# A change to a kernel

A Trainium2 kernel in raw Bass. Each change is traced through the code before it is run; then its result is given, and at the end why.

## The inputs

The reference program's inputs, by name, type and shape:

~~~text
x: float32 [16, 256, 256]
ctx_1024: float32 [16, 256, 256]
mask_BxS2_bk0: bool [16, 256]
mask_1x1xSxS2_ik0: int32 [1, 1, 256, 256]
g_xattn: float32 [4]
g_ffn: float32 [4]
L0_xattn_ln_x_g: float32 [256]
L0_xattn_ln_x_b: float32 [256]
L0_xattn_ln_l_g: float32 [256]
L0_xattn_ln_l_b: float32 [256]
L0_xattn_Wq: float32 [256, 1024]
L0_xattn_Wkv: float32 [256, 2048]
L0_xattn_Wout: float32 [1024, 256]
L0_xattn_ln_o_g: float32 [256]
L0_xattn_ln_o_b: float32 [256]
L0_ffn_Wq: float32 [256, 256]
L0_ffn_bq: float32 [256]
L0_ffn_Wk: float32 [256, 256]
L0_ffn_bk: float32 [256]
L0_ffn_Wv: float32 [256, 256]
L0_ffn_bv: float32 [256]
L0_ffn_Wp: float32 [256, 256]
L0_ffn_bp: float32 [256]
L0_ffn_Wr: float32 [15, 256]
L0_ffn_br: float32 [15]
L0_ffn_Ws: float32 [2, 256]
L0_ffn_bs: float32 [2]
L0_ffn_temperature: float32 [16, 1, 1]
L0_ffn_query_embedding: float32 [16, 1, 16]
L1_xattn_W_out: float32 [256, 256]
L1_xattn_b_out: float32 [256]
L1_ffn_gate_w: float32 [256, 32]
L1_ffn_shared_gate_w: float32 [256, 512]
L1_ffn_shared_up_w: float32 [256, 512]
L1_ffn_shared_down_w: float32 [512, 256]
L1_ffn_routed_gate_w: float32 [32, 256, 512]
L1_ffn_routed_up_w: float32 [32, 256, 512]
L1_ffn_routed_down_w: float32 [32, 512, 256]
L2_xattn_w_sim: float32 [768]
L2_xattn_b_sim: float32 [1]
L2_xattn_W_qv: float32 [1024, 256]
L2_xattn_b_qv: float32 [256]
L2_ffn_Win: float32 [256, 64]
L2_ffn_bin_: float32 [64]
L2_ffn_W1: float32 [64, 16]
L2_ffn_b1: float32 [64, 16]
L2_ffn_W2: float32 [64, 16]
L2_ffn_b2: float32 [64]
L2_ffn_Wout: float32 [64, 256]
L2_ffn_bout: float32 [256]
L3_xattn_w_out: float32 [256, 256]
L3_xattn_b_out: float32 [256]
L3_ffn_router_w: float32 [32, 256]
L3_ffn_router_bias: float32 [32]
L3_ffn_gate_w: float32 [32, 128, 256]
L3_ffn_up_w: float32 [32, 128, 256]
L3_ffn_down_w: float32 [32, 256, 128]
L3_ffn_sgate_w: float32 [512, 256]
L3_ffn_sup_w: float32 [512, 256]
L3_ffn_sdown_w: float32 [256, 512]
~~~

## The kernel

This version passes the check below. Parts that the changes do not touch are left out, as marked.

~~~python
from contextlib import ExitStack
import concourse.bass as bass
from concourse import mybir
P = 128
F32 = mybir.dt.float32
BF16 = mybir.dt.bfloat16
F16 = mybir.dt.float16
I32 = mybir.dt.int32
U32 = mybir.dt.uint32
U8 = mybir.dt.uint8
ALU = mybir.AluOpType
ACT = mybir.ActivationFunctionType
AX = mybir.AxisListType
# ... lines 14 to 31 left out
    def taken(self, name):
        return self.taken_sem[self.slot(name)]
# ... lines 34 to 46 left out
def chain(eng, sem, asked=None, given=None):
    def link(ins):
        link.made += 1
        ins.then_inc(sem, 1)
        eng.wait_ge(sem, link.made)
    link.made = 0
    link.asked, link.root_asked, link.root_given = 0, asked, given
# ... lines 54 to 57 left out
def build(nc, a, out, B, stages):
    T = 2 * B
    D = 256
    C = D // P
    top = ExitStack()
    with top:
        def sb(ctx, name, shape, dt=F32):
            return ctx.enter_context(nc.sbuf_tensor(name, shape, dt))
        def sem(ctx, name):
            made = ctx.enter_context(nc.semaphore(name))
# ... lines 68 to 70 left out
        ident = sb(top, "ident", [P, P])
# ... lines 72 to 76 left out
        acc = top.enter_context(nc.psum_tensor("acc", [P, ACCS, 512], F32))
        e_iota = sb(top, "e_iota", [P, EXPERTS])
        ones = sb(top, "ones", [P, P], BF16)
        earlier = sb(top, "earlier", [P, P], BF16)
# ... lines 81 to 127 left out
        def route_logits(dve, link, r, bank, bank_taken, count):
# ... lines 129 to 131 left out
            else:
                dve.tensor_tensor(r.logits[:], lg, r.bias[:].unsqueeze(1).to_broadcast([P, 2, EXPERTS]), ALU.add).then_inc(bank_taken, 1)
# ... lines 134 to 170 left out
        def on(b):
            return 0 <= b < B
# ... lines 173 to 177 left out
        if "A" in stages:
            with ExitStack() as ph:
# ... lines 180 to 212 left out
                x_t = sb(ph, "a_x_t", [P, C, 256])
# ... lines 214 to 260 left out
                with Stage() as ctx:
# ... lines 262 to 287 left out
                    made = sem(ctx, "a_made")
# ... lines 289 to 373 left out
                    def _(pool):
# ... lines 375 to 382 left out
                        pool.memset(ident[:], 0.0).then_inc(made, 1)
                        pool.wait_ge(made, 1)
                        pool.affine_select(out=ident[:], in_=ident[:], compare_op=ALU.not_equal, fill=1.0, base=0,
                                           pattern=[[-1, P]], channel_multiplier=1).then_inc(made, 1)
                        pool.memset(minus_half[:], -0.5).then_inc(made, 1)
                        for i in range(2):
                            pool.memset(neg_keys[i][:], 0.0).then_inc(made, 1)
                        pool.memset(ones[:], 1.0).then_inc(made, 1)
                        pool.wait_ge(made, 6)
                        pool.affine_select(out=earlier[:], in_=ones[:], compare_op=ALU.is_gt, fill=0.0, base=0,
                                           pattern=[[1, P]], channel_multiplier=-1).then_inc(made, 1)
                        pool.iota(e_iota[:], [[1, EXPERTS]], base=0, channel_multiplier=0, allow_small_or_imprecise_dtypes=True).then_inc(made, 1)
                        pool.memset(q_pad[:], 0.0).then_inc(made, 1)
                        pool.memset(v_pad[:], 1.0).then_inc(made, 1)
# ... lines 397 to 418 left out
                    def _(pe):
# ... lines 420 to 708 left out
                        pe.wait_ge(made, 2)
                        for i in range(-1, B + 2):
                            if i == 1:
                                pe.wait_ge(loaded, 16 * len(loads))
                                pe.wait_ge(made, 10)
# ... lines 714 to 749 left out
                    def _(act):
# ... lines 751 to 758 left out
                        def exps(w, u, t):
                            for j in range(2):
                                wr.wait_taken(act, ("S", w, u, t, j))
                            for j in range(2):
                                h = 2 * u + j
                                ins = act.activation(wide_p[:, h % 4, t, :], wide_p[:, h % 4, t, :], ACT.Exp, scale=-1.0,
                                                     bias=row_min[:, h, t:t + 1], accum_out=row_sum[:, t, h:h + 1])
# ... lines 766 to 817 left out
                        def gate_weights(b):
                            act.wait_ge(gate_logits, b + 1)
                            for t in range(2):
                                act.activation(small[:, t, 32:47], small[:, t, 0:15], ACT.Exp, bias=small[:, t, 28:29],
                                               accum_out=small[:, t, 48:49])
                                act.activation(small[:, t, 50:53], small[:, t, 17:20], ACT.Exp, bias=small[:, t, 28:29],
                                               accum_out=small[:, t, 53:54])
                                ins = act.activation(small[:, t, 54:56], small[:, t, 15:17], ACT.Exp, bias=small[:, t, 29:30],
                                                     accum_out=small[:, t, 56:57])
# ... lines 827 to 830 left out
                        def beside(i, p):
                            f, c0 = i - 1, i - 2
                            if on(c0):
# ... lines 834 to 844 left out
                                if p == 22:
                                    act.wait_ge(e_topped, c0 + 1)
                                    act.activation(rb.score[:, 0, :], rb.top[:, :, 0], ACT.Exp, scale=-1.0).then_inc(e_scored, 1)
# ... lines 848 to 880 left out
                        act.activation(temp[:, 2, :], temp[:, 1, :], ACT.Exp).then_inc(stepped, 1)
# ... lines 882 to 920 left out
                    def _(dve):
# ... lines 922 to 948 left out
                        def invert_sums(w, u, t):
                            dve.wait_ge(weights_ready, 2 * (PAIRS * w + u) + t + 1)
                            dve.reciprocal(w_inv[:, t, 2 * u:2 * u + 2], row_sum[:, t, 2 * u:2 * u + 2]).then_inc(inverted, 1)
# ... lines 952 to 974 left out
                        def f_queries_in(b):
# ... lines 976 to 981 left out
                            dve.tensor_reduce(base[:].rearrange("p (t h) -> p t h", t=2),
                                              sq[:].rearrange("p t (h n) -> p t h n", n=HD), AX.X, ALU.add).then_inc(asked["q"], 1)
                        def f_keys_in(b):
                            nr.wait_full(dve, ("fk", b))
                            dve.tensor_tensor(k_t[:], nslot(("fk", b)).rearrange("p (g n) -> p g n", g=4),
                                              fk_bias[:].unsqueeze(2).to_broadcast([P, 4, 256]), ALU.add).then_inc(nr.taken(("fk", b)), 1)
# ... lines 988 to 1006 left out
                        def maxima(k, b, g):
                            for i in (2 * g, 2 * g + 1):
# ... lines 1009 to 1011 left out
                                dve.tensor_reduce(q_pad[:, :, 2 * i:2 * i + 2, HD].rearrange("p t h -> p h t"), s, AX.X,
                                                  ALU.max, negate=True).then_inc(nr.taken(name), 1)
# ... lines 1014 to 1022 left out
                        def gate_in(b):
                            vr.wait_full(dve, ("gate", b))
                            dve.tensor_tensor(small[:, :, 0:17], vbank[:, 0:34].rearrange("p (t n) -> p t n", t=2),
                                              rs_bias[:].unsqueeze(1).to_broadcast([P, 2, 17]), ALU.add).then_inc(vr.taken(("gate", b)), 1)
# ... lines 1027 to 1065 left out
                        def beside(i, p):
# ... lines 1067 to 1149 left out
                            if on(w):
# ... lines 1151 to 1155 left out
                                if p == 26:
                                    if w == 0:
                                        dve.wait_ge(mask_loaded, 16)
                                        dve.wait_ge(made, 5)
# ... lines 1160 to 1187 left out
                        def constants():
                            dve.wait_ge(loaded, 16 * len(loads))
                            dve.wait_ge(gated, 1)
                            dve.wait_ge(made, 10)
# ... lines 1192 to 1233 left out
        def expert_layer(r, HW, gate, w_experts, first, early, finish):
# ... lines 1235 to 1242 left out
            with ExitStack() as ph:
# ... lines 1244 to 1284 left out
                with Stage() as ctx:
# ... lines 1286 to 1468 left out
                    def _(dve):
# ... lines 1470 to 1491 left out
                        def experts_of_blocks():
                            link(dve.tensor_tensor(passed[:], padded[:, 1, :].unsqueeze(1).to_broadcast([P, 2, E]),
                                                   starts[:].unsqueeze(2).to_broadcast([P, 2, E]), ALU.is_le))
                            link(dve.tensor_reduce(blockf[:], passed[:], AX.X, ALU.add))
# ... lines 1496 to 1576 left out
        if "C" in stages:
            with ExitStack() as ph:
# ... lines 1579 to 1588 left out
                w_fold = sb(ph, "c_w_fold", [P, C, D])
                d_t = sb(ph, "c_d_t", [P, C, 256])
                qs_t = sb(ph, "c_qs_t", [P, C, 256])
# ... lines 1592 to 1614 stand in the diff
                ident_bf = sb(ph, "c_ident_bf", [P, P], BF16)
                inv = sb(ph, "c_inv", [P, 2, HEADS])
                x_inv = sb(ph, "c_x_inv", [P, 2])
                heads = sb(ph, "c_heads", [P, 2, 256])
                heads_t = sb(ph, "c_heads_t", [P, C, 256])
                x_t = sb(ph, "c_x_t", [P, C, 256])
# ... lines 1621 to 1653 left out
                for b in range(B):
                    x_order += [(n, b) for n in ("cD", "cN", "simc", "sim", "best", "AT", "hq", "bcol", "hbar", "qv")]
# ... lines 1656 to 1658 left out
                with Stage() as ctx:
                    xr = Rotation(x_order, 2, [sem(ctx, f"c_x_full{i}") for i in range(2)], [sem(ctx, f"c_x_taken{i}") for i in range(2)])
                    fr = Rotation(f_order, 1, [sem(ctx, "c_f_full")], [sem(ctx, "c_f_taken")])
# ... lines 1662 to 1672 left out
                    x_best_max = sem(ctx, "c_x_best_max_ready")
                    x_soft = sem(ctx, "c_x_soft_ready")
# ... lines 1675 to 1689 left out
                    made = sem(ctx, "c_made")
# ... lines 1691 to 1697 left out
                        (wqv[:], a["L2_xattn_W_qv"].rearrange("(c p) n -> p c n", p=P)),
                        (rows[:, 0, :], every("L2_xattn_b_qv")), (rows[:, 1, :], every("L2_ffn_bout")),
                        (rows[:, 2, :], every("L3_xattn_b_out")),
# ... lines 1701 to 1711 stand in the diff
                    def xbank(name):
                        return ring[:, 2, 512 * xr.slot(name):512 * xr.slot(name) + 512]
                    def nslot(name):
                        return ring[:, nr.slot(name), :]
                    fbank, vbank = acc[:, 0, :], acc[:, 1, :]
# ... lines 1717 to 1748 left out
                    def _(pool):
# ... lines 1750 to 1752 left out
                        def gather(b):
                            for t in range(2):
                                pool.indirect_dma_start(out=yk[:, b % 2, t, :], out_offset=None, in_=rb.results,
# ... lines 1756 to 1762 stand in the diff
                        pool.tensor_copy(ident_bf[:], ident[:]).then_inc(made, 1)
                        for i in range(-4, B + 3):
                            if on(i + 2):
# ... lines 1766 to 1775 left out
                    def _(pe):
# ... lines 1777 to 1802 left out
                        def turn_mask():
                            pe.wait_ge(masked, 1)
                            nr.wait_room(pe, ("mask",))
                            for k in range(2):
                                for t in range(2):
                                    ins = pe.transpose(nslot(("mask",))[:, 256 * k + P * t:256 * k + P * t + P], neg_mask[:, t, k * P:(k + 1) * P], ident[:])
                            ins.then_inc(nr.full(("mask",)), 1)
                        def x_context(b):
                            pe.wait_ge(context_loaded[b % 3], 16 * (b // 3 + 1))
                            xr.wait_room(pe, ("cD", b))
                            for c in range(C):
                                for t in range(2):
                                    ins = pe.transpose(xbank(("cD", b))[:, 256 * c + P * t:256 * c + P * t + P], cb[b % 3][:, t, c * P:(c + 1) * P], ident[:])
                            ins.then_inc(xr.full(("cD", b)), 1)
                        def x_turn(b):
                            pe.wait_ge(x_normed, b + 1)
                            xr.wait_room(pe, ("cN", b))
                            for c in range(C):
                                for t in range(2):
                                    ins = pe.transpose(xbank(("cN", b))[:, 256 * c + P * t:256 * c + P * t + P], normed[:, t, c * P:(c + 1) * P], ident[:])
                            ins.then_inc(xr.full(("cN", b)), 1)
                        def x_row_sim(b):
                            xr.wait_taken(pe, ("cN", b))
                            xr.wait_room(pe, ("simc", b))
                            for t in range(2):
                                for c in range(C):
                                    ins = pe.matmul(xbank(("simc", b))[:, t:t + 1], feats[:, c, t * P:(t + 1) * P], sim_cols[:, 0, c:c + 1],
                                                    start=(c == 0), stop=(c == C - 1), skip_group_check=True)
                            ins.then_inc(xr.full(("simc", b)), 1)
                        def x_sim(b):
# ... lines 1833 to 1835 left out
                            for t in range(2):
                                for c in range(C):
                                    ins = pe.matmul(xbank(("sim", b))[:, 256 * t:256 * t + 256], qs_t[:, c, t * P:(t + 1) * P], d_t[:, c, :],
                                                    start=(c == 0), stop=(c == C - 1), skip_group_check=True)
                            ins.then_inc(xr.full(("sim", b)), 1)
                        def x_best(b):
# ... lines 1842 to 1848 stand in the diff
                            pe.wait_ge(x_divided, b + 1)
                            xr.wait_room(pe, ("AT", b))
                            for k in range(2):
                                for t in range(2):
                                    ins = pe.transpose(xbank(("AT", b))[:, 256 * k + P * t:256 * k + P * t + P], attn[:, t, k * P:(k + 1) * P], ident[:])
                            ins.then_inc(xr.full(("AT", b)), 1)
                        def x_hat(b):
                            xr.wait_taken(pe, ("AT", b))
                            xr.wait_room(pe, ("hq", b))
                            for c in range(C):
                                for k in range(2):
                                    ins = pe.matmul(xbank(("hq", b))[:, 256 * c:256 * c + 256], cb[b % 3][:, k, c * P:(c + 1) * P], attn_t[:, k, :],
                                                    start=(k == 0), stop=(k == 1), skip_group_check=True)
                            ins.then_inc(xr.full(("hq", b)), 1)
                        def x_columns(b):
# ... lines 1864 to 1870 stand in the diff
                            xr.wait_taken(pe, ("bcol", b))
                            xr.wait_room(pe, ("hbar", b))
                            for c in range(C):
                                for t in range(2):
                                    ins = pe.matmul(xbank(("hbar", b))[:, c:c + 1], normed[:, t, c * P:(c + 1) * P], cols[:, 8 + t:9 + t],
                                                    start=(t == 0), stop=(t == 1), skip_group_check=True)
                            ins.then_inc(xr.full(("hbar", b)), 1)
                        def x_project(b, t):
# ... lines 1879 to 1881 left out
                            for j in range(6):
                                ins = pe.matmul(xbank(("qv", b))[:, 256 * t:256 * t + 256], feats[:, j, t * P:(t + 1) * P],
# ... lines 1884 to 1886 left out
                        def f_turn(b):
                            pe.wait_ge(f_ready, b + 1)
                            fr.wait_room(pe, ("gT", b))
                            for c in range(C):
                                for t in range(2):
                                    ins = pe.transpose(fbank[:, 256 * c + P * t:256 * c + P * t + P], f_normed[:, t, c * P:(c + 1) * P], ident[:])
                            ins.then_inc(fr.full(("gT", b)), 1)
# ... lines 1894 to 1900 stand in the diff
                            for j in range(2):
                                n = 4 * j + i
                                ins = pe.matmul(fbank[:, 256 * j:256 * j + 256], bd1[:, n * P:(n + 1) * P], s_t[:],
                                                start=True, stop=True, skip_group_check=True)
                            ins.then_inc(fr.full(("h", b, i)), 1)
                        def f_out(b):
                            fr.wait_taken(pe, ("h", b, 3))
                            fr.wait_room(pe, ("g", b))
                            for i in range(4):
                                for j in range(2):
                                    ins = pe.matmul(fbank[32 * j:32 * j + 32, 0:256], bd2[:, 4 * j + i, 32 * j:32 * j + 32], h_t[:, 4 * j + i, :],
                                                    start=(i == 0), stop=(i == 3), skip_group_check=True)
                            ins.then_inc(fr.full(("g", b)), 1)
                        def f_project(b):
                            fr.wait_taken(pe, ("g", b))
                            for t in range(2):
                                ins = pe.matmul(fbank[:, 256 * t:256 * t + 256], g_t[:, t * P:(t + 1) * P], wo2[:], start=True, stop=True,
                                                skip_group_check=True)
                            ins.then_inc(fr.full(("fo", b)), 1)
                        def n_keys(b):
                            pe.wait_ge(n_values, b + 1)
                            nr.wait_room(pe, ("cT", b))
                            for g in range(4):
                                for t in range(2):
                                    ins = pe.transpose(nslot(("cT", b))[:, 256 * g + P * t:256 * g + P * t + P],
                                                       v_pad[b % 2][:, t, 4 * g:4 * g + 4, :].rearrange("p h s -> p (h s)"), ident[:])
                            ins.then_inc(nr.full(("cT", b)), 1)
                        def n_turn_queries(name):
                            nr.wait_room(pe, name)
                            for g in range(4):
                                for t in range(2):
                                    ins = pe.transpose(nslot(name)[:, 256 * g + P * t:256 * g + P * t + P],
                                                       q_pad[:, t, 4 * g:4 * g + 4, :].rearrange("p h s -> p (h s)"), ident[:])
# ... lines 1934 to 1945 left out
                        def n_by_key(b, g):
                            for i in (2 * g, 2 * g + 1):
                                nr.wait_room(pe, ("T", b, i))
                            for r in range(4):
                                n = 512 * (r % 2)
                                pe.matmul(nslot(("T", b, 2 * g + r // 2))[:, n:n + 512], ident_bf[:], neg_mask_t[:].rearrange("p k n -> p (k n)"),
                                          start=True, stop=False, skip_group_check=True)
                            for k in range(2):
                                for r in range(4):
                                    name = ("T", b, 2 * g + r // 2)
                                    n = 512 * (r % 2) + 256 * k
                                    ins = pe.matmul(nslot(name)[:, n:n + 256], k_t[b % 2][SLOT * r:SLOT * r + SLOT, g, k * P:(k + 1) * P],
                                                    q_t[SLOT * r:SLOT * r + SLOT, g, :], start=False, stop=True, skip_group_check=True)
                                    if k == 1 and r % 2 == 1:
                                        ins.then_inc(nr.full(name), 1)
                        def n_values_out(b, g):
                            name = ("av", b, g // 2)
                            if g % 2 == 0:
                                vr.wait_room(pe, name)
                            for i in (2 * g, 2 * g + 1):
                                nr.wait_taken(pe, ("T", b, i))
                            for k in range(2):
                                for r in range(4):
                                    ins = pe.matmul(vbank[SLOT * r:SLOT * r + SLOT, 256 * (g % 2):256 * (g % 2) + 256],
                                                    v_pad[b % 2][:, k, 4 * g + r, :], probs[:, (2 * g + r // 2) % 4, r % 2, k, :],
                                                    start=(k == 0), stop=(k == 1), skip_group_check=True)
                            if g == 0:
                                ins.then_inc(weights_used, 1)
                            elif g % 2 == 1:
                                ins.then_inc(vr.full(name), 1)
                        def n_turn_out(b):
                            nr.wait_room(pe, ("O", b))
                            vr.wait_taken(pe, ("av", b, 1))
                            for g in range(4):
                                for t in range(2):
                                    ins = pe.transpose(nslot(("O", b))[:, 512 * t + P * g:512 * t + P * g + P], o_t[:, g, t * P:(t + 1) * P], ident[:])
                            ins.then_inc(nr.full(("O", b)), 1)
                        def n_turn_heads(b):
                            nr.wait_taken(pe, ("O", b))
                            vr.wait_room(pe, ("HT", b))
                            for c in range(C):
                                for t in range(2):
                                    ins = pe.transpose(vbank[:, 256 * c + P * t:256 * c + P * t + P], heads[:, t, c * P:(c + 1) * P], ident[:])
                            ins.then_inc(vr.full(("HT", b)), 1)
                        def n_project(b):
                            vr.wait_taken(pe, ("HT", b))
                            for t in range(2):
                                for c in range(C):
                                    ins = pe.matmul(vbank[:, 256 * t:256 * t + 256], heads_t[:, c, t * P:(t + 1) * P], w3[:, c, :],
                                                    start=(c == 0), stop=(c == C - 1), skip_group_check=True)
                            ins.then_inc(vr.full(("cp", b)), 1)
                        def e_turn(b):
                            pe.wait_ge(e_ready, b + 1)
                            vr.wait_room(pe, ("eT", b))
                            for c in range(C):
                                for t in range(2):
                                    ins = pe.transpose(vbank[:, 256 * c + P * t:256 * c + P * t + P], x_e[:, t, c * P:(c + 1) * P], ident[:])
                            ins.then_inc(vr.full(("eT", b)), 1)
                        def e_logits(b):
                            vr.wait_taken(pe, ("eT", b))
                            fr.wait_room(pe, ("lg", b))
                            for t in range(2):
                                for c in range(C):
                                    ins = pe.matmul(fbank[:, EXPERTS * t:EXPERTS * t + EXPERTS], e_t[:, c, t * P:(t + 1) * P], rd.weights[:, c, :],
                                                    start=(c == 0), stop=(c == C - 1), skip_group_check=True)
                            ins.then_inc(fr.full(("lg", b)), 1)
                        def e_count(b):
                            pe.wait_ge(e_chosen, b + 1)
                            fr.wait_room(pe, ("rk", b))
                            route_count(pe, rd, b, fbank).then_inc(fr.full(("rk", b)), 1)
                        for i in range(-4, B + 3):
# ... lines 2017 to 2028 stand in the diff
                            if on(n - 1):
                                n_turn_out(n - 1)
                            if on(n - 2):
# ... lines 2032 to 2069 left out
                            if on(n):
                                nr.wait_taken(pe, ("Q2", n))
                                n_by_key(n, 0)
                            if on(x1):
                                x_row_sim(x1)
                            shared(i, 5)
                            if on(x1):
                                x_sim(x1)
# ... lines 2078 to 2106 stand in the diff
                                x_mean(x1)
                            shared(i, 13)
                            if on(f1):
                                f_hidden(f1, 2)
                            if on(n):
                                n_values_out(n, 3)
# ... lines 2113 to 2116 left out
                    def _(act):
# ... lines 2118 to 2122 left out
                        def e_exps(b):
                            act.wait_ge(e_topped, 2 * b + 2)
                            for t in range(2):
                                act.activation(rd.exps[:, t, 8:8 + EXPERTS], rd.logits[:, t, :], ACT.Exp, bias=rd.sums[:, 0, t:t + 1],
                                               accum_out=rd.sums[:, 1, t:t + 1])
                                ins = act.activation(rd.exps[:, t, 0:8], rd.top[:, t, :], ACT.Exp, bias=rd.sums[:, 0, t:t + 1])
# ... lines 2129 to 2131 left out
                        def x_context(b):
# ... lines 2133 to 2135 left out
                            act.activation(d_t[:], halves(xbank(("cD", b))), ACT.Copy).then_inc(xr.taken(("cD", b)), 1)
                        def x_turn(b):
                            xr.wait_full(act, ("cN", b))
                            act.activation(feats[:, 0:2, :], halves(xbank(("cN", b))), ACT.Copy).then_inc(xr.taken(("cN", b)), 1)
                        def x_exps(b):
                            act.wait_ge(x_max, b + 1)
                            for t in range(2):
                                ins = act.activation(attn[:, t, :], xbank(("sim", b))[:, 256 * t:256 * t + 256], ACT.Exp,
                                                     bias=cols[:, t:t + 1], accum_out=cols[:, 2 + t:3 + t])
# ... lines 2145 to 2152 stand in the diff
                        def x_hat(b):
                            xr.wait_full(act, ("hq", b))
                            act.activation(feats[:, 2:4, :], halves(xbank(("hq", b))), ACT.Copy).then_inc(xr.taken(("hq", b)), 1)
                        def x_columns(b):
                            xr.wait_full(act, ("bcol", b))
                            act.activation(cols[:, 8:10], xbank(("bcol", b))[:, 0:2], ACT.Copy).then_inc(xr.taken(("bcol", b)), 1)
                        def f_turn(b):
                            fr.wait_full(act, ("gT", b))
# ... lines 2161 to 2167 stand in the diff
                                n = 4 * j + i
                                ins = act.activation(h_t[:, n, :], fbank[:, 256 * j:256 * j + 256], ACT.Relu, bias=b1_cols[:, n:n + 1])
# ... lines 2170 to 2176 stand in the diff
                        def n_turn_queries(name):
                            nr.wait_full(act, name)
                            act.activation(q_t[:].rearrange("p g n -> p (g n)"), nslot(name), ACT.Copy).then_inc(nr.taken(name), 1)
                        def n_exps(b, i):
# ... lines 2181 to 2186 left out
                            act.activation(probs[:, i % 4, :, :, :].rearrange("p j k n -> p (j k n)"), nslot(name), ACT.Exp,
                                           scale=D ** -0.5).then_inc(nr.taken(name), 1)
                        def n_values_out(b, n):
                            vr.wait_full(act, ("av", b, n))
                            act.activation(o_t[:, 2 * n:2 * n + 2, :].rearrange("p g n -> p (g n)"), vbank, ACT.Copy).then_inc(vr.taken(("av", b, n)), 1)
# ... lines 2192 to 2203 left out
                        for i in range(-4, B + 3):
# ... lines 2205 to 2207 left out
                            if on(n - 1):
                                n_values_out(n - 1, 1)
# ... lines 2210 to 2250 left out
                            if on(n):
                                n_values_out(n, 0)
# ... lines 2253 to 2268 left out
                    def _(dve):
# ... lines 2270 to 2301 left out
                        def x_maxima(b):
                            xr.wait_full(dve, ("sim", b))
                            dve.tensor_reduce(cols[:, 0:2], xbank(("sim", b)).rearrange("p (t n) -> p t n", t=2), AX.X, ALU.max, negate=True)\
# ... lines 2305 to 2307 left out
                            dve.scalar_tensor_tensor(out=cols[:, 4:6], in0=xbank(("simc", b))[:, 0:2], scalar=b_sim[:, 0:1], in1=cols[:, 0:2],
                                                     op0=ALU.add, op1=ALU.subtract).then_inc(xr.taken(("simc", b)), 1)
                        def x_divide(b):
                            xr.wait_taken(dve, ("sim", b))
                            link(dve.reciprocal(x_inv[:], cols[:, 2:4]))
                            for t in range(2):
                                ins = dve.tensor_scalar(attn[:, t, :], attn[:, t, :], x_inv[:, t:t + 1], None, ALU.mult)
# ... lines 2315 to 2325 stand in the diff
                        def x_fold(b):
                            xr.wait_full(dve, ("hbar", b))
                            dve.tensor_copy(cols[:, 10:12], xbank(("hbar", b))[:, 0:2]).then_inc(xr.taken(("hbar", b)), 1)
                            xr.wait_taken(dve, ("hbar", b))
                            for c in range(C):
                                ins = dve.scalar_tensor_tensor(out=w_fold[:, c, :], in0=wqv[:, 6 + c, :], scalar=cols[:, 10 + c:11 + c],
                                                               in1=wqv[:, c, :], op0=ALU.mult, op1=ALU.add)
                            ins.then_inc(x_folded, 1)
                        def x_add(b):
                            xr.wait_full(dve, ("qv", b))
                            add_out(b, xbank(("qv", b)), gates[:, 2:3], xr.taken(("qv", b)))
                            xr.wait_taken(dve, ("qv", b))
                        def f_add(b):
                            fr.wait_full(dve, ("fo", b))
                            add_out(b, fbank, gates[:, 6:7], fr.taken(("fo", b)))
                            fr.wait_taken(dve, ("fo", b))
# ... lines 2342 to 2365 left out
                        def n_heads(b):
                            nr.wait_full(dve, ("O", b))
                            o = nslot(("O", b)).rearrange("p (t h n) -> p t h n", t=2, n=SLOT)
                            link(dve.reciprocal(inv[:], o[:, :, :, HD]))
                            for t in range(2):
                                ins = dve.tensor_tensor(heads[:, t, :].rearrange("p (h n) -> p h n", n=HD), o[:, t, :, 0:HD],
                                                        inv[:, t, :].unsqueeze(2).to_broadcast([P, HEADS, HD]), ALU.mult)
# ... lines 2373 to 2383 left out
                        def e_rank(b):
                            fr.wait_full(dve, ("rk", b))
                            route_rank(dve, link, rd, b, fbank, fr.taken(("rk", b)), fr.count(("rk", b)))
                        def e_logits(b):
                            if b >= 1:
                                dve.wait_ge(e_expped, b)
                            fr.wait_full(dve, ("lg", b))
                            route_logits(dve, link, rd, fbank, fr.taken(("lg", b)), fr.count(("lg", b)))
                        def e_shares(b):
                            dve.wait_ge(e_expped, b + 1)
                            link(dve.reciprocal(rd.sums[:, 2, :], rd.sums[:, 1, :]))
                            link(dve.tensor_tensor(rd.exps[:, :, 0:4], rd.exps[:, :, 0:4], rd.sums[:, 2, :].unsqueeze(2).to_broadcast([P, 2, 4]), ALU.mult))
                            link(dve.tensor_reduce(rd.sums[:, 3, :], rd.exps[:, :, 0:4], AX.X, ALU.add))
                            link(dve.tensor_scalar(rd.sums[:, 4, :], rd.sums[:, 3, :], 1e-12, None, ALU.max))
                            link(dve.reciprocal(rd.sums[:, 5, :], rd.sums[:, 4, :]))
                            link(dve.tensor_tensor(rd.shares[:, :, 2 * b:2 * b + 2].rearrange("p k t -> p t k"), rd.exps[:, :, 0:4],
                                                   rd.sums[:, 5, :].unsqueeze(2).to_broadcast([P, 2, 4]), ALU.mult))
# ... lines 2401 to 2437 left out
                        for i in range(-4, B + 3):
# ... lines 2439 to 2442 left out
                                x_apply(x1)
                            if i == -3:
                                constants()
# ... lines 2446 to 2452 stand in the diff
                                e_rank(n - 3)
                            if on(n - 2):
                                e_logits(n - 2)
# ... lines 2456 to 2504 left out
                            if on(n - 2):
                                route_choose(dve, link, rd, n - 2, e_topped, e_chosen)
                                dve.tensor_scalar(rd.sums[:, 0, :], rd.top[:, :, 0], -1.0, None, ALU.mult).then_inc(e_topped, 1)
        if "D" in stages:
            expert_layer(rd, 128, gates[:, 7:8], a["experts3"], 0, 2, True)
def lay_out(v):
    import numpy as np
    v = {k: np.asarray(x) for k, x in v.items()}
    d = {k: v[k] for k in ("x", "ctx_1024", "g_xattn", "g_ffn", "L0_xattn_Wq", "L0_xattn_Wkv", "L0_xattn_Wout",
                           "L0_xattn_ln_o_g", "L0_xattn_ln_o_b", "L0_ffn_bq", "L0_ffn_bv", "L0_ffn_bp",
                           "L0_ffn_br", "L0_ffn_bs", "L1_xattn_b_out", "L2_xattn_b_sim", "L2_xattn_W_qv", "L2_xattn_b_qv",
                           "L2_ffn_bout", "L2_ffn_Win", "L2_ffn_Wout", "L3_xattn_b_out", "L1_ffn_gate_w", "L3_ffn_router_bias")}
    def cols(x):
        return x.reshape(-1, P).T
    for n in ("ln_x_g", "ln_x_b", "ln_l_g", "ln_l_b"):
        d[n + "_cols"] = cols(v["L0_xattn_" + n])
# ... lines 2521 to 2534 left out
    d["sim_cols"] = np.concatenate([cols(v["L2_xattn_w_sim"][256 * i:256 * i + 256]) for i in range(3)], 1)
    d["in_col"] = np.stack([v["L2_ffn_bin_"], v["L2_ffn_b2"]], 1)
# ... lines 2537 to 2541 left out
    d["bd1"], d["bd2"] = w1.reshape(64, 1024), w2.reshape(1024, 64)
    d["b1_cols"] = cols(v["L2_ffn_b1"].reshape(-1))
    d["w3_t"] = v["L3_xattn_w_out"].T
# ... lines 2545 to 2568 left out
~~~

## The check

Each version is built for the chip and then run in the instruction-level simulator with its race detector on. The run must end, and the outputs must be finite and agree with the reference within bounds. A version can fail by a data race, a semaphore race, a deadlock, NaN or inf, wrong values, a read of memory that it has not written, or a refusal by the build. The simulator fills memory that was never written with NaN and refuses most reads of bytes that still belong to an earlier tile. The race detector takes semaphore waits and drains, with what follows from them, as order. Queue order serves between TensorE's matmuls and transposes, except in the row-tile case below; on another engine it does not order a compute instruction's write after an earlier compute instruction's read, whatever the distance. It also counts as data races, when nothing orders them, two engines on one PSUM bank and 32-partition quadrant, reads included; two matmuls from different row tiles of one tiling mode into one bank and quadrant; and two Pool instructions in which different Q7 cores both read or both write the same 16 partitions, the cores being counted from each operand's start partition. A wait on an engine's compute instruction covers its earlier compute instructions. Most reads of SBUF or PSUM bytes last written under another tensor's name are refused, padding included.

## Change 1, to the kernel above

~~~diff
--- before.py
+++ after.py
@@ -1592,23 +1592,23 @@
                 attn = sb(ph, "c_attn", [P, 2, 256])
                 attn_t = sb(ph, "c_attn_t", [P, 2, 256])
                 cols = sb(ph, "c_cols", [P, 16])
-                srow = sb(ph, "c_srow", [1, 2, 256])
-                sums = sb(ph, "c_sums", [1, 4])
-                one = sb(ph, "c_one", [1, 2])
+                srow = sb(ph, "c_srow", [P, 2, 256])
+                sums = sb(ph, "c_sums", [P, 4])
                 sim_cols = sb(ph, "c_sim_cols", [P, 3, C])
                 b_sim = sb(ph, "c_b_sim", [P, 1])
                 wqv = sb(ph, "c_wqv", [P, 8, D])
                 rows = sb(ph, "c_rows", [P, 3, D])
-                win = sb(ph, "c_win", [P, C, 64])
                 in_col = sb(ph, "c_in_col", [64, 2])
-                bd1 = sb(ph, "c_bd1", [64, 8 * P])
+                bd1 = sb(ph, "c_bd1", [P, 8 * P])
                 b1_cols = sb(ph, "c_b1_cols", [P, 8])
                 bd2 = sb(ph, "c_bd2", [P, 8, 64])
-                wo2 = sb(ph, "c_wo2", [64, D])
-                s_t = sb(ph, "c_s_t", [64, 256])
-                g_t = sb(ph, "c_g_t", [64, 256])
+                wo2 = sb(ph, "c_wo2", [P, D])
+                s_t = sb(ph, "c_s_t", [P, 256])
+                g_t = sb(ph, "c_g_t", [P, 256])
                 h_t = sb(ph, "c_h_t", [P, 8, 256])
-                w3 = sb(ph, "c_w3", [P, C, D])
+                win_w3 = sb(ph, "c_win_w3", [P, C * 64 + C * D])
+                win = win_w3[:, 0:C * 64].rearrange("p (c n) -> p c n", c=C)
+                w3 = win_w3[:, C * 64:].rearrange("p (c n) -> p c n", c=C)
                 mask_i = sb(ph, "c_mask_i", [P, 2, 256], I32)
                 neg_mask = sb(ph, "c_neg_mask", [P, 2, 256])
                 neg_mask_t = sb(ph, "c_neg_mask_t", [P, 2, 256], BF16)
@@ -1701,11 +1701,11 @@
                     ]
                     loads = [
                         (mask_i[:], a["mask_qk"].rearrange("(t p) k -> p t k", p=P)),
-                        (win[:], a["L2_ffn_Win"].rearrange("(c p) n -> p c n", p=P)),
-                        (in_col[:], a["in_col"]), (bd1[:], a["bd1"]), (b1_cols[:], a["b1_cols"]),
+                        (win, a["L2_ffn_Win"].rearrange("(c p) n -> p c n", p=P)),
+                        (in_col[:], a["in_col"]), (bd1[0:64, :], a["bd1"]), (b1_cols[:], a["b1_cols"]),
                         (bd2[:], a["bd2"].rearrange("(c p) n -> p c n", p=P)),
-                        (wo2[:], a["L2_ffn_Wout"]),
-                        (w3[:], a["w3_t"].rearrange("(c p) n -> p c n", p=P)),
+                        (wo2[0:64, :], a["L2_ffn_Wout"]),
+                        (w3, a["w3_t"].rearrange("(c p) n -> p c n", p=P)),
                         (rd.weights[:], a["route3"].rearrange("(c p) n -> p c n", p=P)),
                         (rd.bias[:], every("L3_ffn_router_bias")),
                     ]
@@ -1756,7 +1756,9 @@
                                                         in_offset=bass.IndirectOffsetOnAxis(ap=rb.slots[:, 0, 2 * b + t:2 * b + t + 1], axis=0))\
                                     .then_inc(y_gathered[b % 2], 16)
                         gather(0)
-                        pool.memset(one[:], 1.0).then_inc(made, 1)
+                        for half in (bd1, wo2, s_t, g_t):
+                            pool.memset(half[64:P, :], 0.0).then_inc(made, 1)
+                        pool.wait_ge(made, 4)
                         pool.memset(q_pad[:], 0.0).then_inc(made, 1)
                         for i in range(2):
                             pool.memset(v_pad[i][:], 1.0).then_inc(made, 1)
@@ -1842,7 +1844,7 @@
                             xr.wait_taken(pe, ("simc", b))
                             xr.wait_room(pe, ("best", b))
                             for t in range(2):
-                                ins = pe.matmul(xbank(("best", b))[0:1, P * t:P * t + P], cols[:, 4 + t:5 + t], ident[:], start=True, stop=True,
+                                ins = pe.matmul(xbank(("best", b))[:, P * t:P * t + P], cols[:, 4 + t:5 + t].to_broadcast([P, P]), ident[:], start=True, stop=True,
                                                 skip_group_check=True)
                             ins.then_inc(xr.full(("best", b)), 1)
                         def x_weights(b):
@@ -1864,7 +1866,7 @@
                             pe.wait_ge(x_soft, b + 1)
                             xr.wait_room(pe, ("bcol", b))
                             for t in range(2):
-                                ins = pe.matmul(xbank(("bcol", b))[:, t:t + 1], srow[0:1, 1, t * P:(t + 1) * P], one[0:1, 0:1], start=True, stop=True,
+                                ins = pe.matmul(xbank(("bcol", b))[:, t:t + 1], srow[:, 1, t * P:(t + 1) * P], ident[:, 0:1], start=True, stop=True,
                                                 skip_group_check=True)
                             ins.then_inc(xr.full(("bcol", b)), 1)
                         def x_mean(b):
@@ -1894,7 +1896,7 @@
                         def f_in(b):
                             fr.wait_taken(pe, ("gT", b))
                             for c in range(C):
-                                ins = pe.matmul(fbank[0:64, 0:256], win[:, c, :], x_t[:, c, :], start=(c == 0), stop=(c == C - 1))
+                                ins = pe.matmul(fbank[:, 0:256], win_w3[:, 64 * c:64 * c + P], x_t[:, c, :], start=(c == 0), stop=(c == C - 1))
                             ins.then_inc(fr.full(("s", b)), 1)
                         def f_hidden(b, i):
                             fr.wait_taken(pe, ("s", b) if i == 0 else ("h", b, i - 1))
@@ -2017,12 +2019,12 @@
                             n, f2, x2, f1, x1 = i, i + 1, i + 2, i + 2, i + 3
                             if i == -3:
                                 pe.wait_ge(x_loaded, 16 * len(x_loads))
-                                pe.wait_ge(made, 1)
                             if i == -2:
+                                pe.wait_ge(made, 4)
                                 pe.wait_ge(loaded, 16 * len(loads))
                                 turn_mask()
                             if i == -1:
-                                pe.wait_ge(made, 5)
+                                pe.wait_ge(made, 8)
                             if on(n):
                                 pe.wait_ge(n_queries, n + 1)
                                 n_turn_queries(("Q", n))
@@ -2078,29 +2080,29 @@
                             shared(i, 6)
                             if on(n):
                                 n_by_key(n, 1)
+                                n_values_out(n, 0)
                             if on(f1):
                                 f_turn(f1)
-                            if on(n):
-                                n_values_out(n, 0)
-                                n_by_key(n, 2)
                             if on(x1):
                                 x_best(x1)
+                            if on(n):
+                                n_by_key(n, 2)
+                                n_values_out(n, 1)
+                            if on(x1):
                                 x_weights(x1)
                             shared(i, 8)
                             if on(f1):
                                 f_in(f1)
                             shared(i, 9)
                             if on(n):
-                                n_values_out(n, 1)
                                 n_by_key(n, 3)
+                                n_values_out(n, 2)
                             if on(f1):
                                 f_hidden(f1, 0)
                             if on(x1):
                                 x_columns(x1)
                                 x_hat(x1)
                             shared(i, 11)
-                            if on(n):
-                                n_values_out(n, 2)
                             if on(f1):
                                 f_hidden(f1, 1)
                             if on(x1):
@@ -2145,8 +2147,8 @@
                             ins.then_inc(xr.taken(("sim", b)), 1)
                         def x_best(b):
                             act.wait_ge(x_best_max, b + 1)
-                            act.activation(srow[0:1, 0, :], xbank(("best", b))[0:1, 0:256], ACT.Exp, bias=sums[0:1, 0:1],
-                                           accum_out=sums[0:1, 1:2]).then_inc(xr.taken(("best", b)), 1)
+                            act.activation(srow[:, 0, :], xbank(("best", b))[:, 0:256], ACT.Exp, bias=sums[:, 0:1],
+                                           accum_out=sums[:, 1:2]).then_inc(xr.taken(("best", b)), 1)
                         def x_weights(b):
                             xr.wait_full(act, ("AT", b))
                             act.activation(attn_t[:], halves(xbank(("AT", b))), ACT.Copy).then_inc(xr.taken(("AT", b)), 1)
@@ -2161,7 +2163,7 @@
                             act.activation(x_t[:], halves(fbank), ACT.Copy).then_inc(fr.taken(("gT", b)), 1)
                         def f_in(b):
                             fr.wait_full(act, ("s", b))
-                            act.activation(s_t[:], fbank[0:64, 0:256], ACT.Identity, bias=in_col[:, 0:1]).then_inc(fr.taken(("s", b)), 1)
+                            act.activation(s_t[0:64, :], fbank[0:64, 0:256], ACT.Identity, bias=in_col[:, 0:1]).then_inc(fr.taken(("s", b)), 1)
                         def f_hidden(b, i):
                             fr.wait_full(act, ("h", b, i))
                             for j in range(2):
@@ -2170,7 +2172,7 @@
                             ins.then_inc(fr.taken(("h", b, i)), 1)
                         def f_out(b):
                             fr.wait_full(act, ("g", b))
-                            act.activation(g_t[:], fbank[0:64, 0:256], ACT.Identity, bias=in_col[:, 1:2]).then_inc(fr.taken(("g", b)), 1)
+                            act.activation(g_t[0:64, :], fbank[0:64, 0:256], ACT.Identity, bias=in_col[:, 1:2]).then_inc(fr.taken(("g", b)), 1)
                         def n_keys(b):
                             nr.wait_full(act, ("cT", b))
                             act.activation(k_t[b % 2][:].rearrange("p g n -> p (g n)"), nslot(("cT", b)), ACT.Copy).then_inc(nr.taken(("cT", b)), 1)
@@ -2315,11 +2317,11 @@
                             ins.then_inc(x_divided, 1)
                         def x_best(b):
                             xr.wait_full(dve, ("best", b))
-                            dve.tensor_reduce(sums[0:1, 0:1], xbank(("best", b))[0:1, 0:256], AX.X, ALU.max, negate=True).then_inc(x_best_max, 1)
+                            dve.tensor_reduce(sums[:, 0:1], xbank(("best", b))[:, 0:256], AX.X, ALU.max, negate=True).then_inc(x_best_max, 1)
                         def x_soften(b):
                             xr.wait_taken(dve, ("best", b))
-                            link(dve.reciprocal(sums[0:1, 2:3], sums[0:1, 1:2]))
-                            dve.tensor_scalar(srow[0:1, 1, :], srow[0:1, 0, :], sums[0:1, 2:3], None, ALU.mult).then_inc(x_soft, 1)
+                            link(dve.reciprocal(sums[:, 2:3], sums[:, 1:2]))
+                            dve.tensor_scalar(srow[:, 1, :], srow[:, 0, :], sums[:, 2:3], None, ALU.mult).then_inc(x_soft, 1)
                         def x_products(b):
                             xr.wait_taken(dve, ("hq", b))
                             dve.tensor_tensor(feats[:, 4:6, :], feats[:, 0:2, :], feats[:, 2:4, :], ALU.mult)
@@ -2446,7 +2448,7 @@
                             if i == -2:
                                 mask_in()
                             if i == -1:
-                                dve.wait_ge(made, 5)
+                                dve.wait_ge(made, 8)
                             if on(n - 1):
                                 n_heads(n - 1)
                             if on(n - 3):
~~~

### Trace

1. Hunks in order.
- H1: `srow`, `sums`, `bd1`, `wo2`, `s_t`, `g_t` grow to 128 partitions. `one` goes. `win` and `w3` become views of `win_w3` [P, 640].
- H2: loads target `win`, `w3`, `bd1[0:64, :]`, `wo2[0:64, :]`. The list length is unchanged.
- H3: Pool zeroes partitions 64..127 of four tensors (four increments of `made`, replacing one), then `pool.wait_ge(made, 4)`.
- H4: PE `x_best` takes a broadcast stationary column and writes 128 partitions of the `best` slot.
- H5: PE `x_columns` contracts over 128 partitions against `ident[:, 0:1]`.
- H6: PE `f_in` takes 128 columns of `win_w3` and writes `fbank[:, 0:256]`.
- H7: PE waits on `made`: 1 removed, 4 added at i == -2, 5 becomes 8.
- H8: PE reorders `n_values_out`, `n_by_key`, `x_best`, `x_weights`.
- H9 to H11: ACT `x_best` widened; `f_in` and `f_out` write partitions 0..63 of `s_t`, `g_t`.
- H12: DVE `x_best` and `x_soften` widened.
- H13: DVE wait on `made`, 5 becomes 8.

2. Count of `made`. The increments are four half memsets (1..4), `q_pad` (5), two `v_pad` (6, 7) and `ident_bf` (8). The old total was 1+1+2+1 = 5, matching the old constant, so 8 is the new total. Can different increments meet 4? `pool.wait_ge(made, 4)` holds the fifth back until the four have landed, so 4 means exactly the zeroing. The removed `pe.wait_ge(made, 1)` guarded only `one`, which is gone.

3. Readers of the zeroed halves. With f1 = i + 2, `f_hidden(0, 0)` runs at i = -2, after `pe.wait_ge(made, 4)` at the top of that trip. `f_project` comes later still. The DMAs and ACT write partitions 0..63 and Pool writes 64..127, so the bytes are disjoint. Each memset covers 64 partitions counted from start 64, on four different tensors, so no two Pool instructions share bytes. Rows 64..127 contribute 0 × 0, and the sums are unchanged.

4. H6 indices. c = 0 reads columns 0..127, which are both chunks of `win`. c = 1 reads 64..191, the second chunk of `win` plus the first 64 columns of `w3`. All lie below 640, under the one name `c_win_w3`, and are loaded before `pe.wait_ge(loaded, 16 * len(loads))`. Output partitions 0..63 equal the old result. Partitions 64..127 hold finite junk that ACT never reads (`fbank[0:64, 0:256]`). `fr.wait_taken(pe, ("gT", b))` frees the whole bank beforehand. `f_hidden` then writes with `start=True` and overwrites the junk.

5. H4, H5 values. out[m, n] = Σ_k cols[k, 4+t] · ident[k, n] = cols[n, 4+t] on every partition m. The second `start=True` (t = 1) clears the written-bits and keeps the data, as the Trainium skill's "PSUM — Partial Sum Buffer" states, so t = 0's columns survive. DVE and ACT fill all 128 rows of `sums` and `srow` identically. In H5, `ident[:, 0:1]` selects row 0, giving out[m] = srow[0, 1, t·128+m] as before. All rows are written by `x_soften` before `pe.wait_ge(x_soft, b + 1)`.

6. Legality of the step-0 stationary operand `to_broadcast([P, P])`. Dim 0 still steps one partition, and the zero step lies along the free dim. The Trainium skill lists steps from -1,023 to 1,024 only for fast weight load, which excludes fp32, and does not say whether a zero step is refused. This stays open as a build risk.

7. Row tiles, new order. In `n_by_key`, the matmuls r = 0..3 use row tiles 32r. Two share a bank only when r is equal, since slot `r // 2` and n = 512·(r % 2) give each r its own bank. The widened matmuls H5, `f_hidden` and `f_project` now use the full 128 rows, so they leave the tiled modes. The `ident_bf` seeding of (2g, 2g+1) follows `nr.wait_room`. No new same-bank pair appears.

8. H8 deadlock test. Per trip, the old PE order was K0, K1, f_turn, V0, K2, x_best, x_weights, f_in, V1, K3, f_hidden0, x_columns, x_hat, V2. The new order is K0, K1, V0, f_turn, x_best, K2, V1, x_weights, f_in, K3, V2, f_hidden0. `xbank` uses `ring[:, 2]`, so `nr` appears to have two slots. K1 then waits for T0 and T1 taken, and K2 waits for T2 and T3 taken.
- V0 waits for T0, T1, which K1 already needed, plus `vr.wait_room` for ("av", n, 0). That room depends on the previous `vr` entry, now needed before `f_turn`.
- V1 waits for T2, T3, which K2 already needed. It moves ahead of `x_weights` and `f_in` and adds no wait.
- K3 keeps its place after `f_in`. V2 waits for T4, T5 (needed by K3) and for the room of ("av", n, 1), which is ACT's `n_values_out(n, 0)`. It now precedes `f_hidden(f1, 0)`, `x_columns` and `x_hat`.
- K2 now follows `x_best`, which waits for DVE taking `simc` and for `sim` taken by ACT `x_exps`. Neither needs K2 unless ACT places the T4 exps before `x_exps`.

9. The question that decides step 8: does ACT execute `f_hidden(f1, 0)`, `x_columns` or `x_hat` before `n_values_out(n, 0)` at line 2252? If so, V2 waits on ACT while ACT waits on PE's later `f_hidden`, and the run stops. Line 2252 stands late in the ACT loop (2204 to about 2268), with about 16 lines after it. Those lines could hold f_hidden 0..3, exps 6 and 7, `x_columns` and `x_hat`. Lines 2210 to 2250 are left out, so the order cannot be read. The diff does not touch the ACT loop.

10. A position estimate from printed lines. In the old PE order V1 came just before K3 and `f_hidden(f1, 0)`, and V2 came after `x_hat`. ACT's copy of av0 could therefore legally sit anywhere between V1 and V2, including after `f_hidden(f1, 0)`. ACT work preceding av0 includes exps 0..5, several query and key copies, `x_context`, `x_turn`, `x_exps`, `x_best`, `x_weights`, `f_turn` and `f_in`. At two lines each this fills about 40 lines without `f_hidden`. The count is consistent with either placement and proves nothing.

11. `probs` reuse, slots i % 4. Exps T4, T5 overwrite what V0 read; they follow K2, which comes after V0 on PE, and a wait on K2's increment covers V0. Exps T6, T7 follow K3, after V1. Exps T0, T1 of the next block overwrite T4, T5's slots after V2, covered by K0 of trip n+1. For n = 0, a middle n and n = B-1 the pattern is the same. The increment of `weights_used` only comes earlier, still once per block.

12. Space. The widened tensors keep their bytes per partition, `win_w3` is 2560 bytes as the two parts were, and `one` is freed, so there is no growth.

13. Weighing. No fault follows from the printed lines. Two risks remain open. The earlier-met one is a build refusal of the zero-step stationary operand. The other is a PE–ACT cycle at V2, which depends on lines left out. The riskiest new access is PE reading the zeroed halves of `bd1` and `s_t`, closed by `pe.wait_ge(made, 4)` together with `pool.wait_ge(made, 4)`. The forecast is a pass, with deadlock as the likeliest alternative.

Verdict before the run: it passes the check (chance of passing: 62 in 100).

### Result

The version passed the check. It also gave the right result on a Trainium2 chip.

## Why change 1 passed

A near version failed with a data race:

~~~text
RaceCondition: Serialization hazard (Pool instruction with Q7 core 0 writing SBUF partitions 64-79 then Pool instruction with Q7 core 4 writing SBUF partitions 64-79): the earlier instruction is Pool instruction #729 and engine Pool is only synchronized with Pool instructions through #723 when the current instruction issues; two Q7 cores both reading, or both writing, the same 16 SBUF partitions at the same time can corrupt data and hang the Pool engine (seen on trn2 hardware). Make the Pool engine wait for the earlier instruction's completion before it issues the current one.
Earlier instruction:
[cut]
~~~

From that version to this one:

~~~diff
--- before.py
+++ after.py
@@ -1759,4 +1759,5 @@
                         for half in (bd1, wo2, s_t, g_t):
                             pool.memset(half[64:P, :], 0.0).then_inc(made, 1)
+                        pool.wait_ge(made, 4)
                         pool.memset(q_pad[:], 0.0).then_inc(made, 1)
                         for i in range(2):
~~~

The weak place is Pool's new `pool.memset(half[64:P, :], 0.0)`. The deciding rule comes from the check's description and the message. Two unordered Pool instructions race when different Q7 cores write the same 16 partitions, with cores counted from each operand's start partition, even if the bytes differ.

A memset starting at 64 puts core 0 on partitions 64-79. An operand starting at 0 puts core 4 there (64 / 16 = 4). That is the pair in the message. #729 is likely one of the four half memsets, and the later instruction is likely `pool.memset(q_pad[:], 0.0)`.

`pool.wait_ge(made, 4)` holds `q_pad`, `v_pad` and `ident_bf` until all four half memsets complete. The four share start 64, so their cores match. In the earlier kernel, `q_pad` followed `pool.memset(one[:], 1.0)`, which starts at partition 0, so no wait was needed.

No chip run of the version without the wait is shown. The version with it was right there.

The trace in hindsight. The pass was reached partly by a wrong cause. Steps 2 and 13 credited `pool.wait_ge(made, 4)` with fixing the count for PE and missed the core hazard. Step 3 tested bytes, which is true but not the rule's test.

Step 8 is false on `x_best` waiting "for `sim` taken by ACT". Its printed waits are `simc` taken and room for `best`. With two slots used in turn (`Rotation` is left out), the earlier tenant is `simc`.

Step 8's two `nr` slots and steps 9 and 10 rested on left-out lines or a guess. The result settles step 6 (the zero-step operand builds and is right on the chip) and step 9 (no deadlock).

To carry over. When a change adds a Pool instruction whose operand starts at a partition other than 0, work out which Q7 core takes each 16 partitions in it and in its Pool neighbours. Where the cores differ and both instructions read, or both write, the same 16 partitions, look for a completion wait or an explicit drain between them, even if the tensors are different.
